# A change to a kernel

A Trainium2 kernel in raw Bass for eight cores. Each change is traced through the code before it is run; then its result is given, and at the end why.

## The inputs

From the reference program:

~~~python
kernel_name = 'mk_seq_postln_d1_jaxref_1024_c6b7c8'
~~~

The reference program's inputs, by name, type and shape, before any split over the cores:

~~~text
L0_attn_x: float32 [8, 2048, 1024]
L0_attn_Wq: float32 [1024, 1024]
L0_attn_bq: float32 [1024]
L0_attn_Wk: float32 [1024, 1024]
L0_attn_bk: float32 [1024]
L0_attn_Wv: float32 [1024, 1024]
L0_attn_bv: float32 [1024]
L0_attn_Wo: float32 [1024, 1024]
L0_attn_bo: float32 [1024]
L0_attn_Wrf: float32 [1, 16, 64, 64]
L0_ffn_base_W: float32 [1024, 1024]
L0_ffn_base_b: float32 [1024]
L0_ffn_disc_mu: float32 [8, 1024]
L0_ffn_disc_sigma: float32 [8, 1024]
L0_ffn_down_W: float32 [8, 1024, 64]
L0_ffn_down_b: float32 [8, 64]
L0_ffn_up_W: float32 [8, 64, 1024]
L0_ffn_up_b: float32 [8, 1024]
L0_ffn_conv_W: float32 [8, 1024, 1024]
L0_ffn_conv_b: float32 [8, 1024]
~~~

## The kernel

This version passes the check below. Parts that the changes do not touch are left out, as marked.

~~~python
from contextlib import ExitStack
import numpy as np
import concourse.bass as bass
import concourse.mybir as mybir
from concourse.bass_utils import run_bass_kernel_spmd
F32 = mybir.dt.float32
BF16 = mybir.dt.bfloat16
AF = mybir.ActivationFunctionType
ALU = mybir.AluOpType
AX = mybir.AxisListType
NCORES = 8
L = 2048
D = 1024
C = 8
LT = 16
E = 8
EPS_ATTN = 1e-6
EPS_LN = 1e-5
W3_H = 0
W3_MSEL = 2048
W3_WD = 3072
W3_WU = 3584
W3_CB = 4104
W3_BB = 3072
Y_MSTAT = 3072
Y_MCOLS = 3264
Y_LTERM = 3280
Y_DISC = 3408
Y_MTMP = 3600
S_TOK = 1
S_FT = 10
S_DEN = 11
S_WO = 20
S_ADD = 21
S_RS = 22
S_AP = 23
S_X2T = 24
NSTEP = S_X2T + 31
NST = 10
LAST = [0, 10, 1, 2, 11, 3, 4, 12, 5, 6, 13, 7, 8, 14, 9, 15]
def build_program():
    nc = bass.Bass("TRN2", target_bir_lowering=False)
    def din(name, shape, dt=F32):
        return nc.dram_tensor(name, shape, dt, kind="ExternalInput").ap()
    xT = din("xT", [128, C * L])
    xtok = din("xtok", [L, D])
    xtok_t = xtok.rearrange("(t p) d -> p t d", p=128)
    wq = din("wq", [128, C * D])
    wk = din("wk", [128, C * D])
# ... lines 50 to 54 left out
    wuaug = din("wuaug", [E * 128, C * 65])
    wct = [din(f"wct{i}", [E * 128, 2 * D]) for i in range(4)]
    smalls = din("smalls", [128, 152])
    rows3 = din("rows3", [1, 3 * D])
# ... lines 59 to 66 left out
    out = nc.dram_tensor("out", [L, D], F32, kind="ExternalOutput").ap()
    out_t = out.rearrange("(t p) d -> t p d", p=128)
    with ExitStack() as ctx:
        def sb(name, shape, dt=BF16):
            return ctx.enter_context(nc.sbuf_tensor(name, shape, dt))
        def pst(name):
            return ctx.enter_context(nc.psum_tensor(name, [128, 512], F32))
        xt = sb("xt", [128, 16384])
        xr = sb("xr", [128, 16384])
        ekr = sb("ekr", [128, 16384])
        w1 = sb("w1", [128, 8192])
        w2 = sb("w2", [128, 8192])
        w3 = sb("w3", [128, 8192])
        w4 = sb("w4", [128, 8192])
        yt = sb("yt", [128, 8192])
# ... lines 82 to 88 left out
        onesf_s = sb("onesf_s", [128, 128], F32)
# ... lines 90 to 96 left out
        mxhl = sb("mxhl", [128, 256])
        lsum = sb("lsum", [128, 16], F32)
        pick = sb("pick", [128, 32], F32)
        rowidx = sb("rowidx", [128, 1], mybir.dt.uint32)
        expidx = sb("expidx", [128, 1], mybir.dt.uint32)
        bdcol = sb("bdcol", [64, 1], F32)
        lnst = sb("lnst", [128, 80], F32)
        epscol = sb("epscol", [128, 1], F32)
        acc = gt.bitcast(F32)[:, 0:1024]
        acct = [gt.bitcast(F32)[:, 1024 + i * 128:1152 + i * 128] for i in range(2)]
        zst = [yt.bitcast(F32)[:, i * 1024:(i + 1) * 1024] for i in range(3)]
        mstat = yt.bitcast(F32)[:, Y_MSTAT:Y_MSTAT + 192]
        mcols = yt.bitcast(F32)[:, Y_MCOLS:Y_MCOLS + 16]
        lterm = yt.bitcast(F32)[:, Y_LTERM:Y_LTERM + 128]
        discw = yt.bitcast(F32)[:, Y_DISC:Y_DISC + 192]
        mtmp = yt.bitcast(F32)[:, Y_MTMP:Y_MTMP + 64]
        bb = w3.bitcast(F32)[64:65, W3_BB:W3_BB + 1024]
        zf = [ekr.bitcast(F32)[:, i * 1024:(i + 1) * 1024] for i in range(8)]
        zf += [w2.bitcast(F32)[:, i * 1024:(i + 1) * 1024] for i in range(NST - 8)]
        pb = [pst(f"pb{i}") for i in range(8)]
        pbb = [p.bitcast(BF16) for p in pb]
        def sem(name):
            return ctx.enter_context(nc.semaphore(name))
        d_const = sem("d_const")
        d_w0 = sem("d_w0")
        d_ident = sem("d_ident")
        d_wk = [sem(f"d_wk{i}") for i in range(8)]
        d_x0 = [sem(f"d_x0_{i}") for i in range(4)]
# ... lines 125 to 131 left out
        d_wbase = sem("d_wbase")
        d_bb = sem("d_bb")
        d_wd = sem("d_wd")
# ... lines 135 to 145 left out
        g_mm = sem("g_mm")
# ... lines 147 to 150 left out
        den_mm = sem("den_mm")
        wo_mm = sem("wo_mm")
        x2t_mm = sem("x2t_mm")
        loss_mm = sem("loss_mm")
        m_mm = sem("m_mm")
        base_mm = sem("base_mm")
        h_mm = sem("h_mm")
# ... lines 158 to 162 left out
        q_ev = sem("q_ev")
        eq_ex = sem("eq_ex")
        den_ln = sem("den_ln")
# ... lines 166 to 170 left out
        h_ev = sem("h_ev")
# ... lines 172 to 181 left out
        dblk_ev = sem("dblk_ev")
# ... lines 183 to 185 left out
        mx_rd = sem("mx_rd")
# ... lines 187 to 189 left out
        res_ad = sem("res_ad")
# ... lines 191 to 193 left out
        x2t_ev = sem("x2t_ev")
        mst_bn = sem("mst_bn")
        m_ch = sem("m_ch")
        l_ch = sem("l_ch")
        e_ch = sem("e_ch")
# ... lines 199 to 202 left out
        st_ad = sem("st_ad")
# ... lines 204 to 208 left out
        g_hone = sem("g_hone")
        def kt(i):
            return kring[:, (i % 3) * 512:(i % 3) * 512 + 512]
        def k2(i):
            return kring[:, 1536 + (i % 3) * 512:2048 + (i % 3) * 512]
        def lnd(i):
            return kring.bitcast(F32)[:, (i % 2) * 512:(i % 2) * 512 + 512]
        def rd(i):
            return kring[:, 2048 + (i % 2) * 512:2560 + (i % 2) * 512]
        def shf(ltb):
            return nring[0:32, (ltb % 2) * 512:(ltb % 2) * 512 + 512]
        def qt(i):
            return ekr[:, (i % 12) * 512:(i % 12) * 512 + 512]
        def phi(i):
            return ekr[:, 6144 + (i % 18) * 512:6656 + (i % 18) * 512]
        def dblk(c):
            return ekr[:, 15360 + c * 128:15488 + c * 128]
        def w0(c):
            return w0pb[:, c * 128:c * 128 + 128]
        def x2t(lt, kc):
            b = (lt // 4) * 4096 + kc * 512 + (lt % 4) * 128
            return xt[:, b:b + 128]
        def mxpart(ltb, part):
            m = mxhl[:, (ltb % 2) * 128:(ltb % 2) * 128 + 128]
            return m.rearrange("p (j x) -> p j x", j=4)[:, :, part * 16:part * 16 + 16]
        def ek4(i):
            ltb, c = divmod(i, 8)
            e = ekr[:, ltb * 4096:ltb * 4096 + 4096].rearrange("p (j f) -> p j f", j=4)
            return e[:, :, c * 128:c * 128 + 128]
        def lns(lt):
            return lnst[:, (lt % 4) * 20:(lt % 4) * 20 + 20]
        blk = ctx.enter_context(nc.Block())
        @blk.tensor
        def _(t):
            for i in range(33):
                if i < 32:
# ... lines 245 to 251 left out
                    for kc in range(C):
                        if i == 0 and kc % 2 == 0:
                            t.wait_ge(d_x0[kc // 2], 16)
                        mm = t.matmul(pb[i % 2][:, 0:512],
                                      w1[:, c * 1024 + kc * 128:c * 1024 + kc * 128 + 128],
                                      xt[:, ltb * 4096 + kc * 512:ltb * 4096 + kc * 512 + 512],
                                      start=(kc == 0), stop=(kc == C - 1))
                    mm.then_inc(k_mm, 1)
                if i >= 1:
                    n = i - 1
# ... lines 262 to 266 left out
                    for j in range(4):
# ... lines 268 to 270 left out
                        mm = t.matmul(o, k2(n)[:, j * 128:j * 128 + 128], negmask_s[:],
                                      start=False, stop=True)
                    mm.then_inc(ek_mm, 1)
            t.wait_ge(ek_ex, 32)
            for g in range(16):
# ... lines 276 to 278 left out
                for lt in range(LT):
                    if g == 0 and lt % 4 == 0:
                        t.wait_ge(d_xr[lt // 4], 16)
                    mm = t.matmul(pb[g % 4][:, 0:512],
                                  xr[:, lt * 1024 + kc * 128:lt * 1024 + kc * 128 + 128],
                                  ekr[:, lt * 1024 + half * 512:lt * 1024 + half * 512 + 512],
                                  start=(lt == 0), stop=(lt == LT - 1))
                mm.then_inc(y_mm, 1)
                if g == 1:
                    t.wait_ge(acc_a, 24)
                    t.wait_ge(d_const, 80)
                    for c in range(C):
                        mm = t.matmul(pb[4][:, c:c + 1], acc[:, c * 128:c * 128 + 128],
                                      onesf_s[:, 0:1], start=True, stop=True)
                    mm.then_inc(dcol_mm, 1)
                if g == 3:
                    t.wait_ge(d_ch, 1)
                    t.matmul(pb[5][:, 0:8], blk1_s[:], dcol[:, 0:8], start=True,
                             stop=True).then_inc(z_mm, 1)
                if g == 5:
                    t.wait_ge(d_ch, 5)
# ... lines 300 to 303 left out
                    t.matmul(pb[4][0:1, 128:256], dbf[:, 8:9], identb_s[:], start=True,
                             stop=True).then_inc(drow_mm, 1)
            t.wait_ge(d_wv, 16)
            t.wait_ge(d_wo, 16)
# ... lines 308 to 310 left out
            for s in range(C + 1):
                if s < C:
# ... lines 313 to 318 left out
                    t.matmul(pb[s % 2][:, 0:128], kring[0:1, s * 128:s * 128 + 128],
                             kring[0:1, 2048 + s * 128:2176 + s * 128],
                             start=False, stop=True).then_inc(n_mm, 1)
                if s >= 1:
                    c = s - 1
                    t.wait_ge(nt_ev, c + 1)
                    for half in range(2):
                        if c >= 2:
                            t.wait_ge((g_eva, g_evv)[half], c - 1)
                        o = pb[2 + 2 * (c % 2) + half][:, 0:512]
                        mm = t.matmul(o, nring[:, c * 128:c * 128 + 128],
                                      w4[:, c * 1024 + half * 512:c * 1024 + half * 512 + 512],
                                      start=True, stop=(c > 0))
                        if c == 0:
                            mm = t.matmul(o, dprow[:],
                                          kring[0:1, 1024 + half * 512:1536 + half * 512],
                                          start=False, stop=True)
                        mm.then_inc(g_mm, 1)
            def base(lt, oh, bank, alone):
                for kc in range(C):
                    wb = kc * 1024 + oh * 512
                    mm = t.matmul(bank[:, 0:512], x2t(lt, kc), w1[:, wb:wb + 512],
                                  start=(kc == 0), stop=(alone and kc == C - 1))
                return mm
            def base_aside(lt):
                t.wait_ge(x2t_ev, lt + 1)
                if lt == 0:
                    t.wait_ge(d_wbase, 16)
                    t.wait_ge(q_ev, 32)
                if lt == 1:
                    t.wait_ge(mx_rd, 32)
                    t.wait_ge(eq_ex, 32)
                if lt == 2:
                    t.wait_ge(den_ln, 32)
                    t.wait_ge(res_ad, 32)
                if lt >= 3:
                    t.wait_ge(st_ad, lt - 2)
                base(lt, 0, pb[2 * (lt % 3)], True)
                base(lt, 1, pb[2 * (lt % 3) + 1], True).then_inc(base_mm, 1)
            for g in range(NSTEP):
                n = g
                if n < 32:
                    ltb, c = divmod(n, 8)
                    if n == 0:
                        t.wait_ge(d_wq, 16)
                        t.wait_ge(nt_ev, 8)
                    if n >= 2:
                        t.wait_ge(q_ev, n - 1)
                    for kc in range(C):
                        wb = kc * 1024 + c * 128
                        xb = ltb * 4096 + kc * 512
                        mm = t.matmul(pb[n % 2][:, 0:512], w2[:, wb:wb + 128],
                                      xt[:, xb:xb + 512], start=(kc == 0), stop=(kc == C - 1))
                    mm.then_inc(q_mm, 1)
                n = g - S_DEN
                if 0 <= n < 32:
                    if n == 0:
                        t.wait_ge(dblk_ev, 1)
                    t.wait_ge(eq_ex, n + 1)
                    if n >= 1:
                        t.wait_ge(den_ln, n)
                    t.matmul(pb[4][:, 0:512], dblk(n % 8), phi(n), start=True,
                             stop=True).then_inc(den_mm, 1)
                n = g - S_TOK
                if 0 <= n < 32:
                    t.wait_ge(q_ev, n + 1)
                    if n == 0:
                        t.wait_ge(g_eva, 8)
                        t.wait_ge(g_evv, 8)
                    if n >= 1:
                        t.wait_ge(mx_rd, n)
                    for j in range(4):
                        mm = t.matmul(pb[2][:, j * 128:j * 128 + 128],
                                      qt(n)[:, j * 128:j * 128 + 128], w0(n % 8), start=True,
                                      stop=True)
                    mm.then_inc(s_mm, 1)
                n = g - S_WO
                if 0 <= n < 32:
                    lt, half = divmod(n, 2)
                    if n % 8 == 0:
                        t.wait_ge(phn, n + 8)
                    if n >= 2:
                        t.wait_ge(res_ad, n - 1)
                    for c in range(C):
                        mm = t.matmul(pb[5 + half][:, 0:512],
                                      phi((lt // 4) * 8 + c)[:, (lt % 4) * 128:
                                                             (lt % 4) * 128 + 128],
                                      gt[:, c * 1024 + half * 512:c * 1024 + half * 512 + 512],
                                      start=(c == 0), stop=(c == C - 1))
                    mm.then_inc(wo_mm, 1)
                if g % 8 == 1 and 9 <= g <= 33:
                    ltb = (g - 9) // 8
                    t.wait_ge(mx_lo, ltb + 1)
                    if g > S_X2T:
                        t.wait_ge(x2t_ev, (g - S_X2T - 1) // 2 + 1)
                    for j in range(4):
                        b = (ltb % 2) * 128 + j * 32
                        mm = t.transpose(pbb[7][0:32, j * 128:j * 128 + 128], mxhl[:, b:b + 32],
                                         identb_s[:])
                    mm.then_inc(mxt_mm, 1)
                n = g - S_FT
                if 0 <= n < 32:
                    ltb, c = divmod(n, 8)
                    if n == 0:
                        t.wait_ge(d_ind, 16)
                    if c == 0:
                        t.wait_ge(shf_ev, ltb + 1)
                    if n >= 1:
                        t.wait_ge(eq_ex, n)
                    t.matmul(pb[3][:, 0:512], w0(c), qt(n), start=True, stop=False)
                    t.matmul(pb[3][:, 0:512], w3[0:32, c * 128:c * 128 + 128], shf(ltb),
                             start=False, stop=True).then_inc(st_mm, 1)
                if g >= S_X2T and (g - S_X2T) % 2 == 0:
                    lt = (g - S_X2T) // 2
                    t.wait_ge(x2_ap, lt + 1)
                    if lt >= 1:
                        t.wait_ge(x2t_ev, lt)
                    t.wait_ge(shf_ev, min(4, (g - 1) // 8))
                    for c in range(C):
                        mm = t.transpose(pbb[7][:, c * 128:c * 128 + 128],
                                         xr[:, lt * 1024 + c * 128:lt * 1024 + c * 128 + 128],
                                         identb_s[:])
                    mm.then_inc(x2t_mm, 1)
                if g >= NSTEP - 3:
                    base_aside(g - NSTEP + 3)
            for lt in range(3, NST):
                base_aside(lt)
                if lt == 3:
                    t.wait_ge(l_ch, 4)
                    t.wait_ge(x2t_ev, LT)
                    t.matmul(pb[6][:, 0:8], onesf_s[:], lsum[:, 0:8], start=True,
                             stop=True).then_inc(loss_mm, 1)
                if 6 <= lt <= 9:
                    ltb = lt - 6
                    if ltb == 0:
                        t.wait_ge(d_wd, 16)
                        t.wait_ge(e_ch, 2)
                    if ltb >= 2:
                        t.wait_ge(h_ev, ltb - 1)
                    for kc in range(C):
                        mm = t.matmul(pb[6 + ltb % 2][0:64, 0:512],
                                      w3[:, W3_WD + kc * 64:W3_WD + kc * 64 + 64],
                                      xt[:, ltb * 4096 + kc * 512:ltb * 4096 + kc * 512 + 512],
                                      start=(kc == 0), stop=(kc == C - 1))
                    mm.then_inc(h_mm, 1)
            t.wait_ge(d_wu, 16)
            t.wait_ge(h_ev, 4)
            for kc in range(C):
                if kc % 2 == 0:
                    t.wait_ge(d_wct[kc // 2], 16)
                for oh in range(2):
                    mm = t.matmul(pb[6 + oh][0:65, 0:512],
                                  w3[:, W3_WU + kc * 65:W3_WU + kc * 65 + 65],
                                  w4[:, kc * 1024 + oh * 512:kc * 1024 + oh * 512 + 512],
                                  start=(kc == 0), stop=(kc == C - 1))
            mm.then_inc(m_mm, 1)
            for i, lt in enumerate(LAST):
                if i == 0:
                    t.wait_ge(st_ad, NST)
                if i >= 4:
                    t.wait_ge(o_ap, i - 3)
                for oh in range(2):
                    bank = pb[2 * (i % 4) + oh]
                    if lt >= NST:
                        base(lt, oh, bank, False)
                        t.matmul(bank[:, 0:512], identb_s[:],
                                 xr[:, lt * 1024 + oh * 512:lt * 1024 + oh * 512 + 512],
                                 start=False, stop=False)
                    if i == 0 and oh == 0:
                        t.wait_ge(m_ev, 1)
                        t.wait_ge(mb_ad, 1)
                        t.wait_ge(g_hone, 1)
                    mm = t.matmul(bank[:, 0:512], w3[0:65, W3_H + lt * 128:W3_H + lt * 128 + 128],
                                  w3[0:65, W3_MSEL + oh * 512:W3_MSEL + oh * 512 + 512],
                                  start=(lt < NST), stop=True)
                mm.then_inc(out_mm, 1)
        @blk.scalar
        def _(a):
            a.preload_act_table_set("natural_log_exp_and_others")
            a.wait_ge(d_const, 80)
# ... lines 499 to 516 left out
            for c in range(C):
                a.wait_ge(g_mm, 2 * c + 1)
                a.activation(gt[:, c * 1024:c * 1024 + 512], pb[2 + 2 * (c % 2)][:, 0:512],
                             AF.Identity, bias=0.0, scale=1.0).then_inc(g_eva, 1)
            a.wait_ge(v_eps, 1)
            for g in range(NSTEP):
# ... lines 523 to 532 left out
                if n < 32:
# ... lines 534 to 536 left out
                    a.activation(qt(n), pb[n % 2][:, 0:512], AF.Identity,
                                 bias=smallsb[:, n % 8:n % 8 + 1], scale=1.0).then_inc(q_ev, 1)
                n = g - S_DEN
                if 0 <= n < 32:
                    a.wait_ge(den_mm, n + 1)
                    a.activation(lnd(n), pb[4][:, 0:512], AF.Ln, bias=0.0,
                                 scale=1.0).then_inc(den_ln, 1)
                    a.wait_ge(den_ln, n + 1)
                    if n >= 2:
                        a.wait_ge(phn, n - 1)
# ... lines 547 to 557 left out
                if 0 <= n < 32:
                    a.wait_ge(st_mm, n + 1)
                    if n >= 18:
                        a.wait_ge(wo_mm, (n - 18) // 8 * 8 + 8)
                    a.activation(phi(n), pb[3][:, 0:512], AF.Exp, bias=0.0,
                                 scale=1.0).then_inc(eq_ex, 1)
            a.wait_ge(v_bd, 3)
            for ltb in range(4):
                a.wait_ge(h_mm, ltb + 1)
                a.activation(w3[0:64, W3_H + ltb * 512:W3_H + ltb * 512 + 512],
                             pb[6 + ltb % 2][0:64, 0:512], AF.Relu, bias=bdcol[:],
                             scale=1.0).then_inc(h_ev, 1)
            a.wait_ge(m_mm, 1)
            a.activation(w3[0:64, W3_MSEL:W3_MSEL + 512], pb[6][0:64, 0:512], AF.Identity,
# ... lines 572 to 591 left out
        def _(v):
# ... lines 593 to 633 left out
            for c in range(C):
                x = v.tensor_scalar(dblk(c), blk1_s[:], dcol[:, 16 + c:17 + c], None, ALU.mult)
            x.then_inc(dblk_ev, 1)
            for s in range(C + 1):
                if s < C:
# ... lines 639 to 647 left out
                if s >= 1:
                    c = s - 1
                    v.wait_ge(g_mm, 2 * c + 2)
                    v.tensor_copy(gt[:, c * 1024 + 512:c * 1024 + 1024],
                                  pb[3 + 2 * (c % 2)][:, 0:512]).then_inc(g_evv, 1)
# ... lines 653 to 663 left out
            v.tensor_mul(iv3[:, :, 2, :], mu3, mi3).then_inc(v_disc, 1)
            v.tensor_scalar(iv3[:, :, 1, :], mi3, -2.0 / 1024.0, None, ALU.mult)
            v.wait_ge(v_disc, 4)
            v.tensor_scalar(iv3[:, :, 0, :], iv3[:, :, 0, :], 1.0 / 1024.0, None, ALU.mult)
            v.tensor_reduce(lsum[:, 8:16], iv3[:, :, 2, :].rearrange("p c e -> p e c"), AX.X,
                            ALU.add).then_inc(v_disc, 1)
            v.wait_ge(v_disc, 5)
            v.tensor_scalar(lsum[:, 8:16], lsum[:, 8:16], 1.0 / 1024.0, None,
                            ALU.mult).then_inc(v_disc, 1)
            pending = []
            for g in range(NSTEP):
                lt, odd = divmod(g - S_AP, 2)
                if 0 <= lt < LT and odd == 0:
                    ls = lns(lt)
                    v.wait_ge(rsa, lt + 1)
                    v.scalar_tensor_tensor(ls[:, 16:17], ls[:, 12:13], -1.0, ls[:, 15:16],
                                           ALU.mult, ALU.mult).then_inc(nma, 1)
                n = g - S_ADD
                if 0 <= n < 32:
                    lt, half = divmod(n, 2)
                    z = zst[lt % 3][:, half * 512:half * 512 + 512]
                    ls = lns(lt)
                    v.wait_ge(wo_mm, n + 1)
                    if lt >= 3:
                        v.wait_ge(x2_ap, lt - 2)
                    v.tensor_add(z, pb[5 + half][:, 0:512],
                                 xr[:, lt * 1024 + half * 512:lt * 1024 + half * 512 + 512]
                                 ).then_inc(res_ad, 1)
                    v.wait_ge(res_ad, n + 1)
                    v.bn_stats(ls[:, half * 6:half * 6 + 6], z).then_inc(bna, 1)
                    if half == 1:
                        v.wait_ge(bna, n + 1)
                        v.bn_aggr(ls[:, 12:14], ls[:, 0:12]).then_inc(aga, 1)
                n = g - S_TOK
                if 0 <= n < 32:
# ... lines 699 to 702 left out
                    v.tensor_reduce(m4[:, :, c, :],
                                    pb[2][:].rearrange("p (j h f) -> p j h f", j=4, h=2), AX.X,
                                    ALU.max, negate=True).then_inc(mx_rd, 1)
                    if c == 7:
                        m3 = m.rearrange("p (j x) -> p j x", j=4)
                        v.wait_ge(mx_rd, n + 1)
                        if ltb >= 2:
                            v.wait_ge(mxt_mm, ltb - 1)
# ... lines 711 to 713 left out
                if g % 8 == 1 and 9 <= g <= 33:
                    ltb = (g - 9) // 8
                    v.wait_ge(mxt_mm, ltb + 1)
                    v.tensor_copy(shf(ltb), pbb[7][0:32, 0:512]).then_inc(shf_ev, 1)
                lt, odd = divmod(g - S_X2T, 2)
                if 0 <= lt < LT and odd == 0:
                    v.wait_ge(x2t_mm, lt + 1)
                    v.tensor_copy(
                        xt[:, (lt // 4) * 4096:(lt // 4) * 4096 + 4096].rearrange(
                            "p (c l) -> p c l", c=C)[:, :, (lt % 4) * 128:(lt % 4) * 128 + 128],
                        pbb[7][:].rearrange("p (c l) -> p c l", c=C)).then_inc(x2t_ev, 1)
                    if lt % 4 == 3:
                        pending.extend((c, lt // 4) for c in range(C))
                for c, q in pending[:1] if g < NSTEP - 1 else pending:
                    v.wait_ge(x2t_ev, 4 * q + 4)
                    v.bn_stats(mstat[:, c * 24 + q * 6:c * 24 + q * 6 + 6],
                               xt[:, q * 4096 + c * 512:q * 4096 + c * 512 + 512]
                               ).then_inc(mst_bn, 1)
                del pending[:1 if g < NSTEP - 1 else 8]
            v.wait_ge(mst_bn, 32)
            for c in range(C):
                x = v.bn_aggr(mcols[:, c * 2:c * 2 + 2], mstat[:, c * 24:c * 24 + 24])
            x.then_inc(m_ch, 1)
            m3 = mcols.rearrange("p (c k) -> p c k", c=C)
            v.wait_ge(m_ch, 1)
            v.tensor_mul(mtmp[:, 0:8], m3[:, :, 0], m3[:, :, 0]).then_inc(m_ch, 1)
            v.wait_ge(m_ch, 2)
            v.tensor_add(m3[:, :, 1], m3[:, :, 1], mtmp[:, 0:8]).then_inc(m_ch, 1)
            def put_aside(lt):
                b0 = pb[2 * (lt % 3)]
                b1 = pb[2 * (lt % 3) + 1]
                v.wait_ge(base_mm, lt + 1)
                v.tensor_add(zf[lt][:, 0:512], b0[:, 0:512], xr[:, lt * 1024:lt * 1024 + 512])
                v.tensor_add(zf[lt][:, 512:1024], b1[:, 0:512],
                             xr[:, lt * 1024 + 512:lt * 1024 + 1024]).then_inc(st_ad, 1)
            lt4 = lterm.rearrange("p (k c e) -> p k c e", k=2, c=C)
            v.wait_ge(m_ch, 3)
            v.tensor_mul(lt4[:, 0], iv3[:, :, 0, :], m3[:, :, 1:2].to_broadcast([128, C, 8]))
            v.tensor_mul(lt4[:, 1], iv3[:, :, 1, :],
                         m3[:, :, 0:1].to_broadcast([128, C, 8])).then_inc(l_ch, 2)
            v.wait_ge(l_ch, 2)
            v.tensor_reduce(lsum[:, 0:8], lterm.rearrange("p (k e) -> p e k", e=8), AX.X,
                            ALU.add).then_inc(l_ch, 1)
            v.wait_ge(l_ch, 3)
            v.tensor_add(lsum[:, 0:8], lsum[:, 0:8], lsum[:, 8:16]).then_inc(l_ch, 1)
            put_aside(0)
            v.wait_ge(loss_mm, 1)
            v.tensor_reduce(pick[:, 0:1], pb[6][:, 0:8], AX.X, ALU.min).then_inc(e_ch, 1)
            v.wait_ge(e_ch, 1)
            v.tensor_scalar(pick[:, 8:16], pb[6][:, 0:8], pick[:, 0:1], None,
                            ALU.is_equal).then_inc(e_ch, 1)
            v.wait_ge(e_ch, 2)
            v.scalar_tensor_tensor(pick[:, 16:24], pick[:, 8:16], -8.0, eidx_s[:], ALU.mult,
                                   ALU.add).then_inc(e_ch, 1)
            v.wait_ge(e_ch, 3)
            v.tensor_reduce(pick[:, 24:25], pick[:, 16:24], AX.X, ALU.min).then_inc(e_ch, 1)
            v.wait_ge(e_ch, 4)
            v.tensor_scalar(rowidx[:], pick[:, 24:25], 128.0, pidx_s[:], ALU.mult, ALU.add)
            v.tensor_copy(expidx[:], pick[:, 24:25]).then_inc(v_idx, 1)
            v.tensor_scalar(pick[0:64, 0:8], pick[0:64, 16:24], pick[0:64, 24:25], None,
                            ALU.is_equal).then_inc(v_bd, 1)
            v.wait_ge(v_bd, 1)
            v.tensor_mul(pick[0:64, 8:16], smallsb[0:64, 144:152],
                         pick[0:64, 0:8]).then_inc(v_bd, 1)
            v.wait_ge(v_bd, 2)
            v.tensor_reduce(bdcol[:], pick[0:64, 8:16], AX.X, ALU.add).then_inc(v_bd, 1)
            for lt in range(1, NST):
                put_aside(lt)
            v.wait_ge(d_cb, 16)
            v.wait_ge(d_bb, 16)
            v.tensor_add(bb, bb, w3[64:65, W3_CB:W3_CB + 1024]).then_inc(v_cb, 1)
            v.wait_ge(m_mm, 1)
            v.wait_ge(v_cb, 1)
            v.tensor_add(w3[64:65, W3_MSEL:W3_MSEL + 512], pb[6][64:65, 0:512],
                         bb[:, 0:512])
            v.tensor_add(w3[64:65, W3_MSEL + 512:W3_MSEL + 1024], pb[7][64:65, 0:512],
                         bb[:, 512:1024]).then_inc(mb_ad, 1)
            z_done = 0
            for i, lt in enumerate(LAST):
                ls = lns(i)
                b0 = pb[2 * (i % 4)]
                b1 = pb[2 * (i % 4) + 1]
                v.wait_ge(out_mm, i + 1)
                if lt < NST:
                    v.tensor_add(b0[:, 0:512], b0[:, 0:512], zf[lt][:, 0:512])
                    v.tensor_add(b1[:, 0:512], b1[:, 0:512], zf[lt][:, 512:1024]).then_inc(z_ad, 1)
                    z_done += 1
                    v.wait_ge(z_ad, z_done)
                if i >= 4:
                    v.wait_ge(o_ap, i - 3)
                v.bn_stats(ls[:, 0:6], b0[:, 0:512])
                v.bn_stats(ls[:, 6:12], b1[:, 0:512]).then_inc(bnb, 1)
                v.wait_ge(bnb, i + 1)
                v.bn_aggr(ls[:, 12:14], ls[:, 0:12]).then_inc(agb, 1)
                v.wait_ge(rsb, i + 1)
                v.scalar_tensor_tensor(ls[:, 16:17], ls[:, 12:13], -1.0, ls[:, 15:16],
                                       ALU.mult, ALU.mult).then_inc(nmb, 1)
        @blk.sync
        def _(sp):
            for dst, ext in ((smallsb, smalls), (onesf_s, onesf), (blk1_s, blk1),
                             (pidx_s, pidx), (eidx_s, eidx)):
                sp.dma_start(dst[:], ext).then_inc(d_const, 16)
            sp.wait_ge(n_mm, 8)
            sp.dma_start(bb, rows3[0:1, 2048:3072]).then_inc(d_bb, 16)
            for i, lt in enumerate(LAST):
                sp.wait_ge(o_ap, i + 1)
                sp.dma_start(out_t[lt], zst[i % 3]).then_inc(d_out[i % 3], 16)
            sp.wait_ge(d_out[0], 16 * 6)
            sp.wait_ge(d_out[1], 16 * 5)
            sp.wait_ge(d_out[2], 16 * 5)
        @blk.gpsimd
        def _(g):
# ... lines 826 to 838 left out
            for i in range(4):
                g.dma_start(xr[:, i * 4096:(i + 1) * 4096].rearrange("p (t d) -> p t d", t=4),
                            xtok_t[:, i * 4:(i + 1) * 4, :]).then_inc(d_xr[i], 16)
            g.dma_start(w3[:], wv).then_inc(d_wv, 16)
            g.dma_start(w4[:], wo).then_inc(d_wo, 16)
            g.dma_start(w2[:], wq).then_inc(d_wq, 16)
            g.wait_ge(ek_mm, 32)
            g.dma_start(kring[0:1, 0:2048], rows3[0:1, 0:2048]).then_inc(d_rows, 16)
            g.dma_start(w1[:], wbase).then_inc(d_wbase, 16)
            g.wait_ge(n_mm, 8)
            g.dma_start(w3[0:32, 0:1024], indhl).then_inc(d_ind, 16)
            g.memset(w3[64:65, W3_H:W3_H + 2048], 1.0).then_inc(g_hone, 1)
            g.wait_ge(g_hone, 1)
            for n in range(32):
                g.wait_ge(rden, n + 1)
                g.tensor_mul(phi(n), phi(n), rd(n)).then_inc(phn, 1)
            by_row = bass.IndirectOffsetOnAxis(ap=rowidx[:, 0:1], axis=0)
            g.wait_ge(g_mm, 16)
            g.wait_ge(v_idx, 1)
            g.indirect_dma_start(w3[:, W3_WD:W3_WD + 512], None, downw, by_row
                                 ).then_inc(d_wd, 16)
            g.indirect_dma_start(w3[:, W3_WU:W3_WU + 520], None, wuaug, by_row
                                 ).then_inc(d_wu, 16)
            for i in range(4):
                g.indirect_dma_start(w4[:, i * 2048:(i + 1) * 2048], None, wct[i],
                                     by_row).then_inc(d_wct[i], 16)
            g.indirect_dma_start(w3[:, W3_CB:W3_CB + 1024], None, convb,
                                 bass.IndirectOffsetOnAxis(ap=expidx[:, 0:1], axis=0)
                                 ).then_inc(d_cb, 16)
    return nc
def _chunkT(wT):
    m = wT.shape[1]
    return np.ascontiguousarray(
        wT.reshape(8, 128, m).transpose(1, 0, 2).reshape(128, 8 * m))
def prep_inputs(inp):
# ... lines 874 to 905 left out
    wct = (convW.transpose(0, 2, 1).reshape(8, 8, 128, 1024)
           .transpose(0, 2, 1, 3).reshape(1024, 8192))
# ... lines 908 to 933 left out
    shared["eidx"] = np.tile(np.arange(8, 16, dtype=f32), (128, 1))
    b1 = np.zeros((128, 128), f32)
# ... lines 936 to 951 left out
    return in_maps
def kernel(**inputs):
    in_maps = prep_inputs(inputs)
    nc = build_program()
    res = run_bass_kernel_spmd(nc, in_maps, core_ids=list(range(NCORES)))
    return np.stack([np.asarray(r["out"], np.float32) for r in res.results], axis=0)
~~~

## The check

Each version is built for the chip and then run in the instruction-level simulator with its race detector on. The run must end, and the outputs must be finite and agree with the reference within bounds. A version can fail by a data race, a semaphore race, a deadlock, NaN or inf, wrong values, a read of memory that it has not written, or a refusal by the build. The simulator fills memory that was never written with NaN and refuses most reads of bytes that still belong to an earlier tile. The race detector takes semaphore waits and drains, with what follows from them, as order. Queue order serves between TensorE's matmuls and transposes, except in the row-tile case below; on another engine it does not order a compute instruction's write after an earlier compute instruction's read, whatever the distance. It also counts as data races, when nothing orders them, two engines on one PSUM bank and 32-partition quadrant, reads included; two matmuls from different row tiles of one tiling mode into one bank and quadrant; and two Pool instructions in which different Q7 cores both read or both write the same 16 partitions, the cores being counted from each operand's start partition. A wait on an engine's compute instruction covers its earlier compute instructions. Most reads of SBUF or PSUM bytes last written under another tensor's name are refused, padding included.

## Change 1, to the kernel above

~~~diff
--- before.py
+++ after.py
@@ -23,10 +23,10 @@
 W3_CB = 4104
 W3_BB = 3072
 Y_MSTAT = 3072
-Y_MCOLS = 3264
-Y_LTERM = 3280
-Y_DISC = 3408
-Y_MTMP = 3600
+Y_MCOLS = 3312
+Y_LTERM = 3328
+Y_DISC = 3456
+Y_MTMP = 3648
 S_TOK = 1
 S_FT = 10
 S_DEN = 11
@@ -36,8 +36,11 @@
 S_AP = 23
 S_X2T = 24
 NSTEP = S_X2T + 31
-NST = 10
-LAST = [0, 10, 1, 2, 11, 3, 4, 12, 5, 6, 13, 7, 8, 14, 9, 15]
+NST = 9
+HELD = (9, 11, 10)
+LAST = [9, 11, 10, 0, 1, 12, 2, 3, 13, 4, 5, 14, 6, 7, 15, 8]
+PART = (3, 7, 11, 14, 15)
+BSTEP = [32, 34, 36, 38, 40, 42, 44, 46, 48, 50, 52, 53]
 def build_program():
     nc = bass.Bass("TRN2", target_bir_lowering=False)
     def din(name, shape, dt=F32):
@@ -105,14 +108,16 @@
         acc = gt.bitcast(F32)[:, 0:1024]
         acct = [gt.bitcast(F32)[:, 1024 + i * 128:1152 + i * 128] for i in range(2)]
         zst = [yt.bitcast(F32)[:, i * 1024:(i + 1) * 1024] for i in range(3)]
-        mstat = yt.bitcast(F32)[:, Y_MSTAT:Y_MSTAT + 192]
+        mstat = yt.bitcast(F32)[:, Y_MSTAT:Y_MSTAT + 240]
         mcols = yt.bitcast(F32)[:, Y_MCOLS:Y_MCOLS + 16]
         lterm = yt.bitcast(F32)[:, Y_LTERM:Y_LTERM + 128]
         discw = yt.bitcast(F32)[:, Y_DISC:Y_DISC + 192]
         mtmp = yt.bitcast(F32)[:, Y_MTMP:Y_MTMP + 64]
         bb = w3.bitcast(F32)[64:65, W3_BB:W3_BB + 1024]
-        zf = [ekr.bitcast(F32)[:, i * 1024:(i + 1) * 1024] for i in range(8)]
-        zf += [w2.bitcast(F32)[:, i * 1024:(i + 1) * 1024] for i in range(NST - 8)]
+        zf = [w2.bitcast(F32)[:, i * 1024:(i + 1) * 1024] for i in range(4)]
+        zf += [w4.bitcast(F32)[:, i * 1024:(i + 1) * 1024] for i in range(4)]
+        zf += [ekr.bitcast(F32)[:, i * 1024:(i + 1) * 1024] for i in range(NST - 8)]
+        wc = ekr[:, 8192:16384]
         pb = [pst(f"pb{i}") for i in range(8)]
         pbb = [p.bitcast(BF16) for p in pb]
         def sem(name):
@@ -340,21 +345,9 @@
                     mm = t.matmul(bank[:, 0:512], x2t(lt, kc), w1[:, wb:wb + 512],
                                   start=(kc == 0), stop=(alone and kc == C - 1))
                 return mm
-            def base_aside(lt):
+            def base_aside(lt, oh, bank):
                 t.wait_ge(x2t_ev, lt + 1)
-                if lt == 0:
-                    t.wait_ge(d_wbase, 16)
-                    t.wait_ge(q_ev, 32)
-                if lt == 1:
-                    t.wait_ge(mx_rd, 32)
-                    t.wait_ge(eq_ex, 32)
-                if lt == 2:
-                    t.wait_ge(den_ln, 32)
-                    t.wait_ge(res_ad, 32)
-                if lt >= 3:
-                    t.wait_ge(st_ad, lt - 2)
-                base(lt, 0, pb[2 * (lt % 3)], True)
-                base(lt, 1, pb[2 * (lt % 3) + 1], True).then_inc(base_mm, 1)
+                base(lt, oh, bank, True).then_inc(base_mm, 1)
             for g in range(NSTEP):
                 n = g
                 if n < 32:
@@ -370,15 +363,6 @@
                         mm = t.matmul(pb[n % 2][:, 0:512], w2[:, wb:wb + 128],
                                       xt[:, xb:xb + 512], start=(kc == 0), stop=(kc == C - 1))
                     mm.then_inc(q_mm, 1)
-                n = g - S_DEN
-                if 0 <= n < 32:
-                    if n == 0:
-                        t.wait_ge(dblk_ev, 1)
-                    t.wait_ge(eq_ex, n + 1)
-                    if n >= 1:
-                        t.wait_ge(den_ln, n)
-                    t.matmul(pb[4][:, 0:512], dblk(n % 8), phi(n), start=True,
-                             stop=True).then_inc(den_mm, 1)
                 n = g - S_TOK
                 if 0 <= n < 32:
                     t.wait_ge(q_ev, n + 1)
@@ -406,6 +390,14 @@
                                       gt[:, c * 1024 + half * 512:c * 1024 + half * 512 + 512],
                                       start=(c == 0), stop=(c == C - 1))
                     mm.then_inc(wo_mm, 1)
+                if g in BSTEP:
+                    i = BSTEP.index(g)
+                    if i == 0:
+                        t.wait_ge(d_wbase, 16)
+                        t.wait_ge(q_ev, 32)
+                    if i >= 2:
+                        t.wait_ge(st_ad, i - 1)
+                    base_aside(i // 2, i % 2, pb[i % 2])
                 if g % 8 == 1 and 9 <= g <= 33:
                     ltb = (g - 9) // 8
                     t.wait_ge(mx_lo, ltb + 1)
@@ -416,6 +408,15 @@
                         mm = t.transpose(pbb[7][0:32, j * 128:j * 128 + 128], mxhl[:, b:b + 32],
                                          identb_s[:])
                     mm.then_inc(mxt_mm, 1)
+                n = g - S_DEN
+                if 0 <= n < 32:
+                    if n == 0:
+                        t.wait_ge(dblk_ev, 1)
+                    t.wait_ge(eq_ex, n + 1)
+                    if n >= 1:
+                        t.wait_ge(den_ln, n)
+                    t.matmul(pb[4][:, 0:512], dblk(n % 8), phi(n), start=True,
+                             stop=True).then_inc(den_mm, 1)
                 n = g - S_FT
                 if 0 <= n < 32:
                     ltb, c = divmod(n, 8)
@@ -439,28 +440,36 @@
                                          xr[:, lt * 1024 + c * 128:lt * 1024 + c * 128 + 128],
                                          identb_s[:])
                     mm.then_inc(x2t_mm, 1)
-                if g >= NSTEP - 3:
-                    base_aside(g - NSTEP + 3)
-            for lt in range(3, NST):
-                base_aside(lt)
-                if lt == 3:
-                    t.wait_ge(l_ch, 4)
-                    t.wait_ge(x2t_ev, LT)
-                    t.matmul(pb[6][:, 0:8], onesf_s[:], lsum[:, 0:8], start=True,
-                             stop=True).then_inc(loss_mm, 1)
-                if 6 <= lt <= 9:
-                    ltb = lt - 6
-                    if ltb == 0:
-                        t.wait_ge(d_wd, 16)
-                        t.wait_ge(e_ch, 2)
-                    if ltb >= 2:
-                        t.wait_ge(h_ev, ltb - 1)
-                    for kc in range(C):
-                        mm = t.matmul(pb[6 + ltb % 2][0:64, 0:512],
-                                      w3[:, W3_WD + kc * 64:W3_WD + kc * 64 + 64],
-                                      xt[:, ltb * 4096 + kc * 512:ltb * 4096 + kc * 512 + 512],
-                                      start=(kc == 0), stop=(kc == C - 1))
-                    mm.then_inc(h_mm, 1)
+            t.wait_ge(mx_rd, 32)
+            t.wait_ge(eq_ex, 32)
+            base_aside(6, 0, pb[2])
+            base_aside(6, 1, pb[3])
+            t.wait_ge(den_ln, 32)
+            base_aside(7, 0, pb[4])
+            t.wait_ge(res_ad, 32)
+            t.wait_ge(l_ch, 4)
+            t.matmul(pb[6][:, 0:8], onesf_s[:], lsum[:, 0:8], start=True,
+                     stop=True).then_inc(loss_mm, 1)
+            base_aside(7, 1, pb[5])
+            t.wait_ge(st_ad, 14)
+            base_aside(8, 0, pb[2])
+            base_aside(8, 1, pb[3])
+            t.wait_ge(d_wd, 16)
+            t.wait_ge(e_ch, 2)
+            t.wait_ge(x2t_ev, 16)
+            for ltb in range(4):
+                if ltb >= 2:
+                    t.wait_ge(h_ev, ltb - 1)
+                for kc in range(C):
+                    mm = t.matmul(pb[6 + ltb % 2][0:64, 0:512],
+                                  w3[:, W3_WD + kc * 64:W3_WD + kc * 64 + 64],
+                                  xt[:, ltb * 4096 + kc * 512:ltb * 4096 + kc * 512 + 512],
+                                  start=(kc == 0), stop=(kc == C - 1))
+                mm.then_inc(h_mm, 1)
+            for i, n_st in ((0, 12), (2, 16), (1, 18)):
+                t.wait_ge(st_ad, n_st)
+                for oh in range(2):
+                    base(HELD[i], oh, pb[2 * i + oh], False)
             t.wait_ge(d_wu, 16)
             t.wait_ge(h_ev, 4)
             for kc in range(C):
@@ -469,18 +478,17 @@
                 for oh in range(2):
                     mm = t.matmul(pb[6 + oh][0:65, 0:512],
                                   w3[:, W3_WU + kc * 65:W3_WU + kc * 65 + 65],
-                                  w4[:, kc * 1024 + oh * 512:kc * 1024 + oh * 512 + 512],
+                                  wc[:, kc * 1024 + oh * 512:kc * 1024 + oh * 512 + 512],
                                   start=(kc == 0), stop=(kc == C - 1))
             mm.then_inc(m_mm, 1)
             for i, lt in enumerate(LAST):
-                if i == 0:
-                    t.wait_ge(st_ad, NST)
                 if i >= 4:
                     t.wait_ge(o_ap, i - 3)
                 for oh in range(2):
                     bank = pb[2 * (i % 4) + oh]
                     if lt >= NST:
-                        base(lt, oh, bank, False)
+                        if lt not in HELD:
+                            base(lt, oh, bank, False)
                         t.matmul(bank[:, 0:512], identb_s[:],
                                  xr[:, lt * 1024 + oh * 512:lt * 1024 + oh * 512 + 512],
                                  start=False, stop=False)
@@ -670,6 +678,12 @@
             v.wait_ge(v_disc, 5)
             v.tensor_scalar(lsum[:, 8:16], lsum[:, 8:16], 1.0 / 1024.0, None,
                             ALU.mult).then_inc(v_disc, 1)
+            def half_aside(i, b):
+                lt, oh = divmod(i, 2)
+                v.wait_ge(base_mm, i + 1)
+                v.tensor_add(zf[lt][:, oh * 512:oh * 512 + 512], pb[b][:, 0:512],
+                             xr[:, lt * 1024 + oh * 512:lt * 1024 + oh * 512 + 512]
+                             ).then_inc(st_ad, 1)
             pending = []
             for g in range(NSTEP):
                 lt, odd = divmod(g - S_AP, 2)
@@ -722,30 +736,27 @@
                         xt[:, (lt // 4) * 4096:(lt // 4) * 4096 + 4096].rearrange(
                             "p (c l) -> p c l", c=C)[:, :, (lt % 4) * 128:(lt % 4) * 128 + 128],
                         pbb[7][:].rearrange("p (c l) -> p c l", c=C)).then_inc(x2t_ev, 1)
-                    if lt % 4 == 3:
-                        pending.extend((c, lt // 4) for c in range(C))
-                for c, q in pending[:1] if g < NSTEP - 1 else pending:
-                    v.wait_ge(x2t_ev, 4 * q + 4)
-                    v.bn_stats(mstat[:, c * 24 + q * 6:c * 24 + q * 6 + 6],
-                               xt[:, q * 4096 + c * 512:q * 4096 + c * 512 + 512]
-                               ).then_inc(mst_bn, 1)
-                del pending[:1 if g < NSTEP - 1 else 8]
-            v.wait_ge(mst_bn, 32)
+                    if lt in PART:
+                        pending.extend((c, PART.index(lt)) for c in range(C))
+                n = len(pending) if g == NSTEP - 1 else 4 if g >= NSTEP - 3 else 1
+                for c, q in pending[:n]:
+                    lo = PART[q - 1] + 1 if q else 0
+                    b = (lo // 4) * 4096 + c * 512 + (lo % 4) * 128
+                    v.wait_ge(x2t_ev, PART[q] + 1)
+                    v.bn_stats(mstat[:, c * 30 + q * 6:c * 30 + q * 6 + 6],
+                               xt[:, b:b + (PART[q] + 1 - lo) * 128]).then_inc(mst_bn, 1)
+                del pending[:n]
+                if g - 1 in BSTEP:
+                    half_aside(BSTEP.index(g - 1), BSTEP.index(g - 1) % 2)
+            v.wait_ge(mst_bn, 40)
             for c in range(C):
-                x = v.bn_aggr(mcols[:, c * 2:c * 2 + 2], mstat[:, c * 24:c * 24 + 24])
+                x = v.bn_aggr(mcols[:, c * 2:c * 2 + 2], mstat[:, c * 30:c * 30 + 30])
             x.then_inc(m_ch, 1)
             m3 = mcols.rearrange("p (c k) -> p c k", c=C)
             v.wait_ge(m_ch, 1)
             v.tensor_mul(mtmp[:, 0:8], m3[:, :, 0], m3[:, :, 0]).then_inc(m_ch, 1)
             v.wait_ge(m_ch, 2)
             v.tensor_add(m3[:, :, 1], m3[:, :, 1], mtmp[:, 0:8]).then_inc(m_ch, 1)
-            def put_aside(lt):
-                b0 = pb[2 * (lt % 3)]
-                b1 = pb[2 * (lt % 3) + 1]
-                v.wait_ge(base_mm, lt + 1)
-                v.tensor_add(zf[lt][:, 0:512], b0[:, 0:512], xr[:, lt * 1024:lt * 1024 + 512])
-                v.tensor_add(zf[lt][:, 512:1024], b1[:, 0:512],
-                             xr[:, lt * 1024 + 512:lt * 1024 + 1024]).then_inc(st_ad, 1)
             lt4 = lterm.rearrange("p (k c e) -> p k c e", k=2, c=C)
             v.wait_ge(m_ch, 3)
             v.tensor_mul(lt4[:, 0], iv3[:, :, 0, :], m3[:, :, 1:2].to_broadcast([128, C, 8]))
@@ -756,7 +767,8 @@
                             ALU.add).then_inc(l_ch, 1)
             v.wait_ge(l_ch, 3)
             v.tensor_add(lsum[:, 0:8], lsum[:, 0:8], lsum[:, 8:16]).then_inc(l_ch, 1)
-            put_aside(0)
+            half_aside(12, 2)
+            half_aside(13, 3)
             v.wait_ge(loss_mm, 1)
             v.tensor_reduce(pick[:, 0:1], pb[6][:, 0:8], AX.X, ALU.min).then_inc(e_ch, 1)
             v.wait_ge(e_ch, 1)
@@ -777,8 +789,8 @@
                          pick[0:64, 0:8]).then_inc(v_bd, 1)
             v.wait_ge(v_bd, 2)
             v.tensor_reduce(bdcol[:], pick[0:64, 8:16], AX.X, ALU.add).then_inc(v_bd, 1)
-            for lt in range(1, NST):
-                put_aside(lt)
+            for i, b in ((14, 4), (15, 5), (16, 2), (17, 3)):
+                half_aside(i, b)
             v.wait_ge(d_cb, 16)
             v.wait_ge(d_bb, 16)
             v.tensor_add(bb, bb, w3[64:65, W3_CB:W3_CB + 1024]).then_inc(v_cb, 1)
@@ -853,14 +865,14 @@
                 g.wait_ge(rden, n + 1)
                 g.tensor_mul(phi(n), phi(n), rd(n)).then_inc(phn, 1)
             by_row = bass.IndirectOffsetOnAxis(ap=rowidx[:, 0:1], axis=0)
-            g.wait_ge(g_mm, 16)
+            g.wait_ge(wo_mm, 32)
             g.wait_ge(v_idx, 1)
             g.indirect_dma_start(w3[:, W3_WD:W3_WD + 512], None, downw, by_row
                                  ).then_inc(d_wd, 16)
             g.indirect_dma_start(w3[:, W3_WU:W3_WU + 520], None, wuaug, by_row
                                  ).then_inc(d_wu, 16)
             for i in range(4):
-                g.indirect_dma_start(w4[:, i * 2048:(i + 1) * 2048], None, wct[i],
+                g.indirect_dma_start(wc[:, i * 2048:(i + 1) * 2048], None, wct[i],
                                      by_row).then_inc(d_wct[i], 16)
             g.indirect_dma_start(w3[:, W3_CB:W3_CB + 1024], None, convb,
                                  bass.IndirectOffsetOnAxis(ap=expidx[:, 0:1], axis=0)
~~~

### Trace

1. Hunks in order.
- Y_ offsets: mstat grows from 192 to 240 words in yt; mcols, lterm, discw and mtmp shift by 48.
- NST=9, HELD, LAST, PART, BSTEP.
- zf moves: tiles 0-3 in w2, 4-7 in w4, 8 in ekr; wc is ekr[8192:16384].
- `base_aside` becomes per half, and `base_mm`/`st_ad` count halves.
- The den matmul moves after the mxhl transposes.
- Twelve base halves run in the step loop on pb[0] and pb[1].
- The tail is re-ordered: pb2-5 asides, loss in pb6, h in pb6/pb7, HELD bases.
- The m matmul reads wc.
- Vector gets `half_aside`, and mstat has five parts.
- Pool waits on `wo_mm` 32 and gathers into wc.

2. Space in yt: 4096 words. mstat 3072-3312, mcols 3312-3328, lterm 3328-3456, discw 3456-3648, mtmp 3648-3712. No overlap; zst ends at 3072.

3. mstat layout: stride 30 per c, five parts of 6 words; c=7 ends at 240. PART bounds: q=0 lo 0 to 3, 512 columns; q=3 lo=12 to 14, b=3*4096+c*512, 384 columns; q=4 lo=15, b offset 384, 128 columns. Do unequal counts break `bn_aggr`? Each bn_stats record has 6 words for a piece, which normally include counts, and the even/odd halves of 384 and 128 are whole. The Trainium skill does not say how bn_aggr weighs records; six words (count, mean and spread for each of two halves) fit weighting. This stays a small risk of wrong values.

4. Pending counts: part q enters at g=24+2*lt: 30, 38, 46, 52, 54. Pops of one per step: 30-37 clear q0; 38-45 q1; 46-51 take six of q2, and g=52 is NSTEP-3, so n=4. At 52 q3 joins: 2+8=10, minus 4 gives 6; at 53 minus 4 gives 2; at 54 +8 = 10, all taken. The total is 40 and `v.wait_ge(mst_bn, 40)` agrees. `x2t_ev` at q=3 waits 15, available at g=52 because lt=14 is copied then.

5. BSTEP against x2t: i//2 = 0 at g=32; lt=0 was transposed at 24. At g=42, i=5 needs lt 2; at 52 i=10 needs lt 5, copied at g=34. Base halves on PE come before x2t in the same step, with old values. Satisfied.

6. The xt overwrite: x2t copies at g=24 write xt columns for lt=0 while Q matmuls (n<32, ltb=3 at g 24-31) read block 3. Block 3 is written from lt=12, g=48. Unchanged, with PE order through x2t_mm covering it.

7. pb[0]/pb[1] for base: q matmuls finish at g=31 and `t.wait_ge(q_ev, 32)` at i=0 covers both banks' evacuation. i=2 waits st_ad 1, where half 0 read pb0; i=3 waits st_ad 2. i=11 waits st_ad 10. Vector does `half_aside(i)` at g-1 in BSTEP: g=33..53 and 54. For g=52, 53: i=10 handled at g=53 and i=11 at 54. PE at g=53 waits st_ad 10, meaning half 9 done in Vector's g=51. No cycle with x2t: PE's g=53 base precedes nothing Vector needs at g=51. PE at g=34 waits st_ad 1 from Vector g=33. Vector at g=33 needs base_mm 1 (PE g=32), wo_mm for n=12 (PE g=32), mxt_mm 4 (PE g=33), x2t none at odd g. All lie on PE before g=34, so it drains.

8. WO at PE g=34: `res_ad` n-1 =13 needs Vector n=12 at g=33, which precedes half_aside(0). Consistent.

9. zf[0-3] on w2 (wq): 8192 bf16 is 4096 words, four tiles. w2's last reader is the Q matmul n=31; half_aside waits base_mm 1, whose matmul follows those in PE order, and a wait on it covers earlier ones. zf[4-7] on w4: w4's last reader is g_mm in the G stage, before. Old w4 gathers now go to wc, so no other writer remains; the wo load itself finished before d_wo. Reads of w4 through a bitcast view share the tensor's own name, as the passing code does with w2.

10. zf[8] in ekr[0:2048]: qt slots 0-3. Written by half_aside(16), (17). Readers of qt: score matmuls and FT matmuls, on PE before base 8. Writers: Scalar q_ev, covered by PE's q_ev wait and base_mm. Disjoint from phi (6144 on).

11. wc in ekr[8192:16384] covers phi slots 4-17 (6144+18*512=15360) and dblk. Readers: WO matmuls, closed by Pool's `g.wait_ge(wo_mm, 32)`; den matmuls reading dblk and phi finish before those on PE (den n=31 at g=42, WO n=31 at g=51), and wo_mm covers earlier ones. Pool's own phi writes: WO waits `phn`, 32 by n=24, so they are complete. The Scalar exp writes: covered by den's eq_ex. dblk Vector writes: dblk_ev through PE. wc is written through ekr's name and read through it. Closed.

12. Moving den after WO, within step g: WO n=g-20 waits `phn` n+8. At n=24 (g=44) it wants phn 32, needing rden 32, den 31 at g=42. At n=0 (g=20): phn 8 needs den 7 at g=18. At n=16, g=36: phn 24 needs den 23 at g=34. Fine. The mxhl transposes at g=9.. wait mx_lo, from Vector's TOK step n=7 at g=8. At g=17, the transposes wait x2t_ev only for g>24. Den now before FT: FT n=g-10 waits eq_ex n, and den n=g-11 waits eq_ex n+1=g-10, the same value. Scalar's den Ln comes before its exp in step g; den needs exp from the prior step. No cycle. Could phi slot reuse break? Exp n>=18 waits wo_mm (n-18)//8*8+8: n=18 at g=28 wants wo_mm 8, WO n=7 at g=27. FT of n=18 on PE at g=28 is later than that. Fine; n=26, g=36: wo_mm 16, g=35.

13. Is there a problem with the WO wait at g=20 delaying den? WO wants phn up to 8 in advance, given den through g-2. Scalar's Ln and rd ring: Scalar `phn` n-1 from Pool, no new need. Closed.

14. Tail. pb2: mx_rd 32; pb3: eq_ex 32; pb4: den_ln 32; pb5, pb6: res_ad 32. Then `t.wait_ge(l_ch, 4)`, from Vector before half_aside(12). Vector reaches l_ch after mst_bn 40 and half_aside(11), on base_mm 12 from PE g=53. No cycle. base_mm counts: 12 in loop, then 13, 14 (tile 6), 15, 16 (tile 7), 17, 18. Vector order 12,13 then pick, then 14-17. PE waits st_ad 14 before base 8 into pb2/3: half_aside(12), (13) gives 14. Good.

15. Vector's pick reads pb6 up to e_ch 2; the h matmul waits e_ch 2 and x2t_ev 16; pb7 was last read by x2t copies, closed. `d_wd` needs v_idx, wo_mm 32; v_idx follows half_aside(13) and loss_mm, all issued earlier on PE. Scalar's h Relu waits v_bd 3, ahead of half_aside(14). ltb=2 waits h_ev 1. Good.

16. HELD: (0,12) tile 9 into pb0/1, read last by halves 10 and 11, st_ad 12. (2,16) tile 10 into pb4/5, last read halves 14, 15. (1,18) tile 11 into pb2/3. LAST = 9,11,10: i=0 pb0, i=1 tile 11 = HELD[1] pb2, i=2 tile 10 = HELD[2] pb4. Match. HELD base `start=(kc==0)` opens groups; identity and H matmuls continue with start=False. Other matmuls between use pb6/pb7 only, so bits survive.

17. i=3, lt=0: pb6/7, `start=True` onto m's banks. Readers: Scalar's m_ev and Vector's mb_ad, waited at i=0. The m_ev value 1 at i=0 is unchanged, its increment lines being left out; the old code reached pb6 at i=3 under the same waits.

18. Output order: LAST holds 9,11,10,0,1,12,2,3,13,4,5,14,6,7,15,8: all sixteen. Does Vector's z path hold? lt<9 uses zf after st_ad, same engine: write in half_aside, read as zf at i=3. A same-engine read-after-write on Vector needs a wait or an explicit drain: `v.wait_ge(out_mm, i+1)` follows PE's wait on st_ad 18, so all 18 writes are ordered.

19. `lns(i)` at i=0..3 against earlier lns(lt): unchanged. At i=0, lt=9 no longer takes z_ad; z_done counts 9. Scalar's tail could wait on z_ad or NST-based tests in unseen lines; only o_ap, bnb/agb appear. Old i=1 lt=10 already had the no-zf form.

20. bn_stats at i=0 reads b0 after out_mm 1; lns written by old Scalar/Vector steps; `lnst` slot 0 was last used by lt=12, whose readers ended under x2_ap, before x2t 16 and so before out_mm. For i=1..3 likewise.

21. wbase in w1: d_wbase waited at i=0 now g=32; Pool issues it early after ek_mm. Its DMA and `wct` 4 gathers cover 2048 columns each, 8192 total, exact. xr at half_aside(i): x2 final values read by x2t matmul, written by Scalar under x2_ap, which PE waited for before x2t; ordered through base_mm.

22. PSUM engine overlap: pb0 half i on Vector while PE writes pb1: distinct banks. The pb0 rewrite waits st_ad. Pool's later wait on wo_mm 32 cannot stall PE, since WO's last is in the loop.

23. Forecast: the riskiest new access is the wct gather into ekr over phi and dblk; `g.wait_ge(wo_mm, 32)` closes it. Remaining doubt is unequal bn_aggr parts and unseen Scalar lines. A pass is expected.

Verdict before the run: it passes the check (chance of passing: 79 in 100).

### Result

The version passed the check. It also gave the right result on a Trainium2 chip.

## Why change 1 passed

A near version deadlocked:

~~~text
DeadlockException: Deadlock detected!
simulate(): machine quiescent with 5 timeline(s) still parked — deadlock:
  Core 0: DVE is stuck at I-4186 (EventSemaphore, just before kernel.py:753): mst_bn (Sem195) is 38 and must be >= 40. Everything found on this core that adds to it has run; DVE I-4183 (BNStats, kernel.py:746) is the last in program order.
  Core 0: PE is stuck at I-2398 (EventSemaphore, just before kernel.py:451): l_ch (Sem197) is 0 and must be >= 4. DVE I-4201 (TensorTensor, kernel.py:763) would add 2, but comes 15 instructions after I-4186, where DVE is stuck; 2 more instructions would add to it.
[cut]
~~~

From that version to this one:

~~~diff
--- before.py
+++ after.py
@@ -739,5 +739,5 @@
                     if lt in PART:
                         pending.extend((c, PART.index(lt)) for c in range(C))
-                n = 8 if g == NSTEP - 1 else 4 if g >= NSTEP - 3 else 1
+                n = len(pending) if g == NSTEP - 1 else 4 if g >= NSTEP - 3 else 1
                 for c, q in pending[:n]:
                     lo = PART[q - 1] + 1 if q else 0
~~~

The easiest place to break is the statistics drain. Vector waits `v.wait_ge(mst_bn, 40)`, and every count comes from one `bn_stats` popped off `pending`. Each of the five `PART` ends adds eight entries, at steps 30, 38, 46, 52 and 54.

One pop per step clears part 0 in steps 30 to 37 and part 1 in 38 to 45, then takes six of part 2 in 46 to 51. At step 52 the list holds 2 + 8 = 10 and four go. At 53 four more go, leaving 2. At 54, the last step, eight arrive and the list again holds 10. `n = len(pending) if g == NSTEP - 1` takes all ten: 30 + 10 = 40.

The near version takes `n = 8` there and drops two, so the semaphore ends at 38, which is the number in its message. DVE then parks at I-4186, with I-4183 the last instruction that adds. The adds to `l_ch` stand behind that wait, so PE parks on `l_ch` at 0 of 4. That a wait cannot pass when too few increments are issued follows from the code, and the message confirms it. The moved bases, `zf` and `wc` are held by `st_ad`, `base_mm` and `g.wait_ge(wo_mm, 32)`.

The trace in hindsight. Step 4 decided it: its pops, leaving 2 at step 53 and taking 10 at step 54, give 40, and the near run's 38 confirms the arithmetic. Step 7 is false in "PE at g=34 waits st_ad 1": step 34 is i=1, which has no `st_ad` wait; i=2 at step 36 waits for 1. The conclusion of no cycle stands. Step 19 is false in "only o_ap, bnb/agb appear": the printed tail also has `rsb`, `nmb`, `out_mm` and `z_ad`. Step 21 is false in giving the `wbase` DMA 2048 columns: `g.dma_start(w1[:], wbase)` moves all 8192 at once, and only the four gathers take 2048 each. The correct output settles step 3's doubt over unequal `bn_stats` parts for these inputs only as far as the choice of expert, which is all that these statistics feed. Steps 19 to 21 lean on left-out Scalar lines, and step 3 guessed at the weighing in `bn_aggr`.

To carry over. When work is deferred through a list and drained a few entries per step, run the list length to the last step and compare the total popped with the count that the later wait demands.
